# A change to a kernel

A Trainium2 kernel in raw Bass. Each change is traced through the code before it is run; then its result is given, and at the end why.

## The inputs

From the reference program:

~~~python
kernel_name = 'mk_perceiver_d2_seqx_r4_699a8a'
~~~

The reference program's inputs, by name, type and shape:

~~~text
x: float32 [16, 64, 256]
ctx_1024: float32 [16, 1024, 256]
fside_BxS2_0: float32 [16, 1024]
mask_BxS2_bf0: bool [16, 1024]
mask_BxS2_bk0: bool [16, 1024]
L0_xattn_Wq: float32 [256, 256]
L0_xattn_bq: float32 [256]
L0_xattn_Wkv: float32 [256, 512]
L0_xattn_bkv: float32 [512]
L0_xattn_Wout: float32 [256, 256]
L0_xattn_bout: float32 [256]
L0_attn_Wq: float32 [256, 256]
L0_attn_bq: float32 [256]
L0_attn_Wk: float32 [256, 256]
L0_attn_bk: float32 [256]
L0_attn_Wv: float32 [256, 256]
L0_attn_bv: float32 [256]
L0_ffn_w_router: float32 [256, 8]
L0_ffn_w1: float32 [8, 256, 1024]
L0_ffn_w2: float32 [8, 1024, 256]
L0_ffn_bias: float32 [1, 1, 256]
L1_xattn_Wq_w: float32 [256, 256]
L1_xattn_Wq_b: float32 [256]
L1_xattn_Wkv_w: float32 [512, 256]
L1_xattn_Wkv_b: float32 [512]
L1_xattn_out_w: float32 [256, 256]
L1_xattn_out_b: float32 [256]
L1_attn_w_qkv: float32 [256, 768]
L1_attn_w_proj: float32 [256, 256]
L1_attn_b_proj: float32 [256]
L1_ffn_w_gate: float32 [704, 256]
L1_ffn_w_up: float32 [704, 256]
L1_ffn_w_down: float32 [256, 704]
~~~

## The kernel

This version passes the check below. Parts that the changes do not touch are left out, as marked.

~~~python
from contextlib import ExitStack
import numpy as np
import concourse.bass as bass
from concourse import mybir
ALU = mybir.AluOpType
ACT = mybir.ActivationFunctionType
F32 = mybir.dt.float32
F32R = mybir.dt.float32r
U32 = mybir.dt.uint32
U8 = mybir.dt.uint8
AX = mybir.AxisListType.X
P = 128
B, S, D = 16, 64, 256
S2 = 1024
H, HD = 16, 16
T = B * S
NT = T // P
G = D // P
HG = H // G
# ... lines 20 to 35 left out
    def __init__(self, eng, sem, base=0):
        self.eng, self.sem, self.base, self.n = eng, sem, base, 0
# ... lines 38 to 53 left out
def normalize_block(nc, tag, moments, x, xn, xnT, ident, by_position=False):
    with ExitStack() as ctx:
        sb = lambda n, s: ctx.enter_context(nc.sbuf_tensor(f"{tag}_{n}", s, F32))
        sem = lambda n: ctx.enter_context(nc.semaphore(f"{tag}_{n}"))
        rstd, shifted, power = sb("rstd", [P, NT]), sb("shifted", [P, NT]), sb("power", [P, NT])
# ... lines 59 to 61 left out
        block = ctx.enter_context(nc.Block())
        @block.vector
        def _(dve):
            c = Chain(dve, stat_step)
            c.add(dve.memset(power[:, :], -0.5))
            c.add(dve.tensor_scalar(shifted[:, :], moments[:, :, 1], EPS, None, ALU.add))
            dve.wait_ge(rooted, 1)
            for i in range(NT):
                dve.tensor_scalar(xn[:, i, :], x[:, i, :], moments[:, i, 0:1], rstd[:, i:i + 1],
                                  ALU.subtract, ALU.mult).then_inc(normed, 1)
        @block.gpsimd
        def _(pool):
            pool.wait_ge(stat_step, 2)
            pool.tensor_tensor(rstd[:, :], shifted[:, :], power[:, :], ALU.pow).then_inc(rooted, 1)
        @block.tensor
        def _(pe):
            for i in range(NT):
# ... lines 79 to 81 left out
                for g in range(G):
                    at = (g * 2 + i % 2) * P
# ... lines 84 to 87 left out
        def _(act):
            for j in range(NT // 2):
                act.wait_ge(turned, j + 1)
                out, turned_ = xnT[:, :, j * 2 * P:(j + 1) * 2 * P], ps[j % 2][:, :].rearrange("p (g t) -> p g t", g=G)
                if by_position:
                    batches = 2 * P // S
# ... lines 94 to 100 stand in the diff
        psum = lambda n, s: ctx.enter_context(nc.psum_tensor(f"{tag}_{n}", s, F32))
        raw = sb("raw", [P, G, S2])
        ctx_hi, ctx_lo = ([sb(f"ctx_{k}{i}", [P, G, S2], F32R) for i in range(2)] for k in ("hi", "lo"))
        bias_sb = [sb(f"bias{i}", [P, S2]) for i in range(2)]
        key_hi, key_lo = (sb(f"key_{k}", [P, G, S2], F32R) for k in ("hi", "lo"))
        keys = sb("keys", [STACK, PAIRS, S2], F32R)
        value = [sb(f"value{i}", [P, KT_TILES, D]) for i in range(2)]
        stacked_q = sb("stacked_q", [STACK, PAIRS, S])
        qbd = [sb(f"qbd{i}", [STACK, PAIRS, 2, S], F32R) for i in range(2)]
        negated = [sb(f"negated{i}", [P, S2]) for i in range(2)]
        prob = [sb(f"prob{i}", [P, S2]) for i in range(2)]
        probT = sb("probT", [P, PAIRS // G, KT_TILES, P])
        negmax, total, inverse = sb("negmax", [P, 2]), sb("total", [P, 2]), sb("inverse", [P, 2])
        half = sb("half", [P, S])
# ... lines 115 to 118 left out
        shifted, power = sb("shifted", [P, NT]), sb("power", [P, NT])
        xn_flat = probT[:, 0:2, :, :].rearrange("p a k q -> p (a k q)")
        xn = xn_flat.rearrange("p (i d) -> p i d", i=NT)
        xnT = probT[:, 2:4, :, :].rearrange("p a k q -> p (a k q)").rearrange("p (g t) -> p g t", g=G)
        q_whole = [prob[i][:, 0:512] for i in range(2)]
        q_hi, q_lo = (lambda g, at: negated[g][:, at]), (lambda g, at: xn_flat[:, g * T + at.start:g * T + at.stop])
        ps_s = [psum(f"scores{i}", [P, S2]) for i in range(2)]
        ps_t = [psum(f"turn{i}", [P, 4 * P]) for i in range(2)]
        ps_o, ps_p = psum("out", [P, 512]), psum("proj", [P, 512])
# ... lines 128 to 135 left out
        qbd_ready, scores_ready, max_ready = sem("qbd_ready"), sem("scores_ready"), sem("max_ready")
        exp_done, inverse_ready, prob_ready = sem("exp_done"), sem("inverse_ready"), sem("prob_ready")
        turn_ready, turn_copied_a, turn_copied_v = sem("turn_ready"), sem("turn_copied_a"), sem("turn_copied_v")
        half_weighed = sem("half_weighed")
        pv_done, half_ready, out_copied = sem("pv_done"), sem("half_ready"), sem("out_copied")
        block = ctx.enter_context(nc.Block())
# ... lines 142 to 171 left out
        def _(sp):
# ... lines 173 to 201 left out
            for c in range(T // 512):
                sp.wait_ge(q_step, 3 * G * (c + 1))
                at = slice(c * 512, (c + 1) * 512)
                for g in range(G):
                    sp.dma_start(q_rows[0, g * P:(g + 1) * P, at], q_hi(g, at)).then_inc(q_stored, 16)
                    sp.dma_start(q_rows[1, g * P:(g + 1) * P, at], q_lo(g, at)).then_inc(q_stored, 16)
# ... lines 208 to 214 left out
                for n in range(4 * g, 4 * g + 4):
                    load_keys(n)
# ... lines 217 to 225 stand in the diff
                for n in range(4 * g, 4 * g + 4):
                    sp.wait_ge(scores_ready, 8 * b + n + 1)
                    load_keys(n)
            def body(b, par):
                if not in_last(b, 1):
                    next_keys(b, 0)
                if not in_last(b, 2):
                    sp.wait_ge(qbd_ready, G * b + 2 * G)
# ... lines 234 to 378 left out
            def invert(b, n):
                s = 8 * b + n
                dve.wait_ge(exp_done, s + 1)
                if not (is_first(b) and n < 2):
                    dve.wait_ge(prob_ready, s - 1)
                dve.reciprocal(inverse[:, n % 2:n % 2 + 1], total[:, n % 2:n % 2 + 1]).then_inc(inverse_ready, 1)
            def copy_turn(b, n):
                s = 8 * b + n
                g, j = n // 4, n % 4
                dve.wait_ge(turn_ready, 2 * s + 2)
                if j == 0 and not (is_first(b) and g == 0):
                    dve.wait_ge(pv_done, 2 * b + g)
                dve.tensor_copy(probT[:, j, 4:8, :], ps_t[1][:, :].rearrange("p (k q) -> p k q", k=4)
                                ).then_inc(turn_copied_v, 1)
            def copy_out(b, g):
                dve.wait_ge(pv_done, 2 * b + g + 1)
                dve.tensor_scalar(half[:, :], ps_o[:, 0:S], half_mask[:, 0:1], bv[:, g:g + 1],
                                  ALU.mult, ALU.add).then_inc(half_ready, 1)
                dve.wait_ge(half_ready, 2 * b + g + 1)
                dve.scalar_tensor_tensor(out=oT[:, g, bass.ds(b * S, S)], in0=ps_o[:, S:2 * S],
                                         scalar=half_mask[:, 1:2], in1=half[:, :],
                                         op0=ALU.mult, op1=ALU.add).then_inc(out_copied, 1)
# ... lines 401 to 474 left out
            def copy_turn(b, n):
                s = 8 * b + n
                g, j = n // 4, n % 4
                act.wait_ge(turn_ready, 2 * s + 1)
                if j == 0 and not (is_first(b) and g == 0):
                    act.wait_ge(half_weighed, 2 * b + g)
                act.copy(probT[:, j, 0:4, :], ps_t[0][:, :].rearrange("p (k q) -> p k q", k=4)
                         ).then_inc(turn_copied_a, 1)
# ... lines 483 to 527 left out
            def divide(b, n):
                pool.wait_ge(inverse_ready, 8 * b + n + 1)
                pool.nop(nofuse=True)
                pool.tensor_scalar(prob[n % 2][:, :], prob[n % 2][:, :], inverse[:, n % 2:n % 2 + 1], 1.0,
                                   ALU.mult, ALU.mult).then_inc(prob_ready, 1)
# ... lines 533 to 552 left out
def project_block(nc, tag, aT, w, b_row, x, moments, loads):
    with ExitStack() as ctx:
        ps = [ctx.enter_context(nc.psum_tensor(f"{tag}_y{i}", [P, D], F32)) for i in range(2)]
        stats = ctx.enter_context(nc.sbuf_tensor(f"{tag}_stats", [P, NT, 6], F32))
        ready, biased, added, seen, loaded = (ctx.enter_context(nc.semaphore(f"{tag}_y_{n}"))
                                              for n in ("ready", "biased", "added", "seen", "loaded"))
        block = ctx.enter_context(nc.Block())
        @block.sync
        def _(sp):
            for out, in_ in loads:
                sp.dma_start(out, in_).then_inc(loaded, 16)
            sp.wait_ge(loaded, 16 * len(loads))
        @block.gpsimd
        def _(pool):
            for i in range(NT):
                pool.tensor_tensor(x[:, i, :], x[:, i, :], b_row, ALU.add).then_inc(biased, 1)
        @block.tensor
        def _(pe):
            for i in range(NT):
                if i >= 2:
                    pe.wait_ge(added, i - 1)
                for k in range(G):
                    last = pe.matmul(ps[i % 2][:, :], aT[:, k, i * P:(i + 1) * P], w[:, k, :],
                                     start=(k == 0), stop=(k == G - 1))
                last.then_inc(ready, 1)
        @block.vector
        def _(dve):
            for i in range(NT):
                dve.wait_ge(ready, i + 1)
                dve.wait_ge(biased, i + 1)
                dve.tensor_tensor(x[:, i, :], x[:, i, :], ps[i % 2][:, :], ALU.add).then_inc(added, 1)
# ... lines 584 to 590 stand in the diff
        qk = [sb(f"qk{i}", [P, 2, H, HD]) for i in range(2)]
        straight, swapped = sb("straight", [P, 2, H, HD]), sb("swapped", [P, 2, H, HD])
        roped = [sb(f"roped{i}", [P, 2 * D]) for i in range(2)]
        ps_qk = [ctx.enter_context(nc.psum_tensor(f"{tag}_qk_ps{i}", [P, 2 * D], F32)) for i in range(2)]
        ps_v = [ctx.enter_context(nc.psum_tensor(f"{tag}_v_ps{i}", [P, D], F32)) for i in range(2)]
# ... lines 596 to 602 stand in the diff
                pe.wait_ge(summed, i + 1)
                if i >= 2:
                    pe.wait_ge(turn_copied, i - 1)
                for c in range(4):
                    last = pe.transpose(ps_t[i % 2][:, c * P:(c + 1) * P], roped[i % 2][:, c * P:(c + 1) * P], ident)
                last.then_inc(turned, 1)
# ... lines 609 to 615 stand in the diff
                for k in range(G):
                    last = pe.matmul(ps_v[i % 2][:, :], xnT[:, k, i * P:(i + 1) * P], wqkv[:, k, 2 * D:3 * D],
# ... lines 618 to 623 left out
        def _(act):
            def copy_turn(i):
                act.wait_ge(turned, i + 1)
                act.copy(qkT[:, :, i * P:(i + 1) * P], ps_t[i % 2][:, :].rearrange("p (c t) -> p c t", c=4)
                         ).then_inc(turn_copied, 1)
# ... lines 629 to 635 stand in the diff
        @block.vector
        def _(dve):
            for i in range(NT):
                x = qk[i % 2]
                flat = x[:, :, :, :].rearrange("p c h d -> p (c h d)")
                dve.wait_ge(projected, i + 1)
                if b_row is None:
                    dve.tensor_copy(flat, ps_qk[i % 2][:, :]).then_inc(qk_copied, 1)
                else:
                    dve.tensor_tensor(flat, ps_qk[i % 2][:, :], b_row[:, 0:2 * D], ALU.add).then_inc(qk_copied, 1)
                    dve.tensor_tensor(value[:, i, :], ps_v[i % 2][:, :], b_row[:, 2 * D:3 * D], ALU.add
                                      ).then_inc(v_copied, 1)
# ... lines 648 to 650 left out
                wide = lambda t, n: t.unsqueeze(2).to_broadcast([P, 2, H, n])
                dve.tensor_tensor(straight[:, :, :, :], x[:, :, :, :], wide(cos[:, :, :], HD), ALU.mult
                                  ).then_inc(rotated, 1)
                for a in range(2):
                    mine = slice(a * 8, a * 8 + 8) if halves else slice(a, HD, 2)
                    other = slice(8 - a * 8, 16 - a * 8) if halves else slice(1 - a, HD, 2)
                    dve.tensor_tensor(swapped[:, :, :, mine], x[:, :, :, other], wide(sin[:, :, mine], HD // 2),
                                      ALU.mult).then_inc(rotated, 1)
                dve.wait_ge(rotated, 3 * i + 3)
                if i >= 2:
# ... lines 661 to 830 stand in the diff
        ready = ctx.enter_context(nc.semaphore(f"{tag}_b_ready"))
        added, seen = (ctx.enter_context(nc.semaphore(f"{tag}_b_{n}")) for n in ("added", "seen"))
        stats = ctx.enter_context(nc.sbuf_tensor(f"{tag}_stats", [P, NT, 6], F32))
        loaded = ctx.enter_context(nc.semaphore(f"{tag}_b_loaded"))
        block = ctx.enter_context(nc.Block())
        @block.sync
        def _(sp):
            for out, in_ in loads:
                sp.dma_start(out, in_).then_inc(loaded, 16)
            sp.wait_ge(loaded, 16 * len(loads))
        @block.tensor
        def _(pe):
            for i in range(NT):
                if i >= 2:
                    pe.wait_ge(added, i - 1)
                for g in range(G):
                    last = pe.transpose(ps[i % 2][:, g * P:(g + 1) * P], aT[:, g, i * P:(i + 1) * P], ident)
                last.then_inc(ready, 1)
        @block.vector
        def _(dve):
            for i in range(NT):
                dve.wait_ge(ready, i + 1)
                dve.tensor_tensor(x[:, i, :], x[:, i, :], ps[i % 2][:, :], ALU.add).then_inc(added, 1)
                take_moments(dve, i, x, stats, moments, added, seen)
            take_moments(dve, NT, x, stats, moments, added, seen)
            dve.wait_ge(seen, 2 * NT)
def route_block(nc, tag, xn, xnT, w_router, rank_from, before, all_ones, places, columns, ids, weight, gather_at, scatter_at,
                stored_rows, loads):
    with ExitStack() as ctx:
        sb = lambda n, s, d=F32: ctx.enter_context(nc.sbuf_tensor(f"{tag}_{n}", s, d))
        sem = lambda n: ctx.enter_context(nc.semaphore(f"{tag}_{n}"))
        logit, score, rest, same, key = (sb(n, [P, NT, E]) for n in ("logit", "score", "rest", "same", "key"))
        chosen = [sb(f"chosen{k}", [P, NT, E]) for k in range(2)]
        either, earlier, fits, row = (sb(n, [P, NT, E]) for n in ("either", "earlier", "fits", "row"))
        top, best, total = sb("top", [P, NT]), sb("best", [P, NT]), sb("total", [P, NT])
        at, ok, spill = sb("at", [P, NT, 2]), sb("ok", [P, NT, 2]), sb("spill", [P, NT, 2])
# ... lines 867 to 873 left out
        logits_ready, shifted, exp_done, step = sem("logits_ready"), sem("shifted"), sem("exp_done"), sem("step")
        counted, ranks_ready, marked, table_ready = sem("counted"), sem("ranks_ready"), sem("marked"), sem("table_ready")
        loaded, rows_stored = sem("loaded"), sem("rows_stored")
        block = ctx.enter_context(nc.Block())
        wide = lambda t: t.unsqueeze(2).to_broadcast([P, NT, E])
        @block.sync
        def _(sp):
            sp.dma_start(stored_rows.rearrange("(i p) d -> p i d", p=P), xn[:, :, :]).then_inc(rows_stored, 16)
            for out, in_ in loads:
                sp.dma_start(out, in_).then_inc(loaded, 16)
            sp.wait_ge(rows_stored, 16)
            sp.wait_ge(loaded, 16 * len(loads))
# ... lines 886 to 900 left out
        def _(act):
            act.wait_ge(shifted, 1)
            act.activation(score[:, :, :], logit[:, :, :], ACT.Exp).then_inc(exp_done, 1)
# ... lines 904 to 961 left out
    loads = [(t[e][:, :, :], w[e].rearrange("(c p) d -> p c d", p=P)) for e in range(2) for t, w in ((up, w1), (down, w2))]
# ... lines 963 to 965 left out
        sb = lambda n, s, d=F32: ctx.enter_context(nc.sbuf_tensor(f"{tag}_{n}", s, d))
        sem = lambda n: ctx.enter_context(nc.semaphore(f"{tag}_{n}"))
        psum = lambda n, s: ctx.enter_context(nc.psum_tensor(f"{tag}_{n}", s, F32))
        CT, FT = CAPACITY // P, FF // P
        rows = [sb(f"rows{i}", [P, CT, D]) for i in range(3)]
# ... lines 971 to 974 left out
        ps_t, ps_h, ps_y = psum("t", [P, G, CAPACITY]), [psum(f"h{i}", [P, CAPACITY]) for i in range(3)], [psum(f"y{i}", [P, D]) for i in range(2)]
# ... lines 976 to 979 left out
        turned, turn_copied, hidden_ready, gelu_done = sem("turned"), sem("turn_copied"), sem("hidden_ready"), sem("gelu_done")
# ... lines 981 to 983 left out
        block = ctx.enter_context(nc.Block())
# ... lines 985 to 1061 left out
            def copy_turn(e):
                dve.wait_ge(turned, e + 1)
                dve.tensor_copy(rowsT[e % 2][:, :, :], ps_t[:, :, :]).then_inc(turn_copied, 1)
# ... lines 1065 to 1110 left out
        blocks = width // HD
        self.peak, self.scale, self.inverse = (sb(f"{tag}_{n}", [P, blocks]) for n in ("peak", "scale", "inverse"))
        self.v, self.power, self.sum = (sb(f"{tag}_{n}", [P, width]) for n in ("v", "power", "sum"))
    def run(self, dve, c, out, x, rows=P):
        n = x.shape[-1]
        blocks = n // HD
# ... lines 1117 to 1119 left out
        wide = lambda t: t[r, 0:blocks].unsqueeze(2).to_broadcast([rows, blocks, HD])
        v, power, total = cut(self.v), cut(self.power), cut(self.sum)
        peak, scale, inverse = (q[r, 0:blocks] for q in (self.peak, self.scale, self.inverse))
        c.link(dve.tensor_reduce(peak, by_block(x), AX, ALU.max, apply_absolute_value=True))
# ... lines 1124 to 1164 left out
        sb = lambda n, s: ctx.enter_context(nc.sbuf_tensor(f"{tag}_{n}", s, F32))
        sem = lambda n: ctx.enter_context(nc.semaphore(f"{tag}_{n}"))
        psum = lambda n, s: ctx.enter_context(nc.psum_tensor(f"{tag}_{n}", s, F32))
# ... lines 1168 to 1174 left out
        ps_t, ps_y, ps_x = psum("t", [P, 8, P]), psum("y", [P, D]), psum("x", [P, G, 2 * P])
        tokens_quantized, tokens_turned, tokens_copied = (sem(f"tokens_{n}") for n in ("quantized", "turned", "copied"))
        gate_ready, up_ready, silu_done, gated = sem("gate_ready"), sem("up_ready"), sem("silu_done"), sem("gated")
        step, quantized, turned, turn_copied = sem("step"), sem("quantized"), sem("turned"), sem("turn_copied")
        down_ready, added, stored = sem("down_ready"), sem("added"), sem("stored")
        block = ctx.enter_context(nc.Block())
# ... lines 1181 to 1225 left out
            def copy_turn(i):
                act.wait_ge(turned, i + 1)
                if i >= 2:
                    act.wait_ge(down_ready, i - 1)
                act.copy(hiddenT[i % 2][:, 0:KC - 1, :], ps_t[:, 0:KC - 1, :])
                m = tails[-1][1]
                act.copy(hiddenT[i % 2][0:m, KC - 1, :], ps_t[0:m, KC - 1, :]).then_inc(turn_copied, 1)
# ... lines 1233 to 1277 left out
        def _(sp):
            for i in range(NT):
                sp.wait_ge(added, i + 1)
                sp.dma_start(out.rearrange("(i p) d -> i p d", p=P)[i], x[:, i, :]).then_inc(stored, 16)
            sp.wait_ge(stored, 16 * NT)
def start_block(nc, tag, loads, looked_away, looked_at, side, rows_out):
    with ExitStack() as ctx:
        sb = lambda n, d: ctx.enter_context(nc.sbuf_tensor(f"{tag}_{n}", [B, S2], d))
        sem = lambda n: ctx.enter_context(nc.semaphore(f"{tag}_{n}"))
        away, at, side_sb, row0, row1 = sb("away", U8), sb("at", U8), sb("side", F32), sb("row0", F32), sb("row1", F32)
        masks_loaded, loaded, step, stored = sem("masks_loaded"), sem("loaded"), sem("step"), sem("stored")
        block = ctx.enter_context(nc.Block())
        @block.vector
        def _(dve):
            dve.wait_ge(masks_loaded, 48)
            dve.tensor_scalar(row0[:, :], away[:, :], -MASKED, None, ALU.mult).then_inc(step, 1)
            dve.tensor_scalar(row1[:, :], at[:, :], -1.0, MASKED, ALU.add, ALU.mult).then_inc(step, 1)
            dve.wait_ge(step, 2)
            dve.tensor_tensor(row1[:, :], row1[:, :], side_sb[:, :], ALU.add).then_inc(step, 1)
        @block.sync
        def _(sp):
# ... lines 1299 to 1305 left out
            sp.wait_ge(loaded, 16 * len(loads))
            sp.wait_ge(stored, 32)
def recycle_semaphores(nc):
    used = sorted(nc.released_uncleared_semaphores)
    with nc.Block() as block:
        @block.gpsimd
        def _(pool):
            first = 0
            for i in range(1, len(used) + 1):
                if i == len(used) or used[i] != used[i - 1] + 1:
                    pool.sem_clear(range(used[first], used[i - 1] + 1))
                    first = i
def perceiver(nc, io, out):
    with ExitStack() as ctx:
        scope = [ctx]
        def sb(name, shape, dt=F32):
            return scope[-1].enter_context(nc.sbuf_tensor(name, shape, dt))
        dram = lambda n, s: nc.dram_tensor(n, s, F32).ap()
# ... lines 1324 to 1330 stand in the diff
        zeroed = ctx.enter_context(nc.semaphore("zeroed"))
        fp4_stored = dram("gate_up_stored", [P, G, 2 * GU]), dram("down_stored", [GU, D])
        eye = ident[:, :]
        def cross(n):
            with ExitStack() as own:
                scope.append(own)
                wo, bo = sb(f"cross{n}_wo_sb", [P, G, D]), sb(f"cross{n}_bo_sb", [P, D])
                w = {k: by_rows(f"cross{n}_{k}") for k in ("wq", "wk", "wv")}
# ... lines 1339 to 1346 stand in the diff
        def attend(n, finish_last):
            with ExitStack() as own:
# ... lines 1349 to 1361 stand in the diff
                    loads.append((last[:, :, :], by_rows("self1_wp")))
# ... lines 1363 to 1371 stand in the diff
                else:
                    gated(lambda loads: project_block(nc, "self1_proj", oT, last, rows[:, :], x, moments, loads))
                scope.pop()
        def experts(finish_last):
            with ExitStack() as own:
                scope.append(own)
                w_router, rank_from = sb("w_router_sb", [P, G, E]), sb("rank_from_sb", [P, NT, E])
                xn, xnT = sb("moe_xn", [P, NT, D]), sb("moe_xnT", [P, G, T])
                before, all_ones, b_row = sb("before_sb", [P, P]), sb("ones_sb", [P, P]), sb("moe_b_sb", [P, D])
# ... lines 1381 to 1394 left out
        def gated(finish_last):
            with ExitStack() as own:
# ... lines 1397 to 1399 left out
                xn, xnT = sb("gated_xn", [P, NT, D]), sb("gated_xnT", [P, G, T])
# ... lines 1401 to 1403 left out
                             (downT[0:left, whole, :], fp4_stored[1][whole * P:])])
                normalize_block(nc, "gated_norm", moments, x, xn, xnT, eye)
# ... lines 1406 to 1412 stand in the diff
        cross(1)
def constants():
    p = np.arange(P)
    f = np.float32
# ... lines 1417 to 1422 left out
    for n, angle in enumerate((angle0, angle1)):
        c, s = np.cos(angle.astype(np.float64)), np.sin(angle.astype(np.float64))
        if n == 0:
            c, s = np.concatenate([c, c], 1), np.concatenate([-s, s], 1)
        else:
            c, s = np.repeat(c, 2, 1), np.stack([-s, s], -1).reshape(P, HD)
        for k, scale in enumerate((QSCALE, 1.0)):
# ... lines 1430 to 1441 stand in the diff
        "all_ones": np.ones((P, P), f),
        "places": np.tile(np.arange(P, dtype=f), (P, 1)),
        "columns": np.tile(np.arange(SLOT_COLUMNS + 1, dtype=f) * P, (P, 1)),
# ... lines 1445 to 1477 left out
    io = {k[3:]: nc.dram_tensor(k, v.shape, mybir.dt.from_np(v.dtype), kind="ExternalInput").ap()
          for k, v in arrays.items()}
# ... lines 1480 to 1483 left out
~~~

## The check

Each version is built for the chip and then run in the instruction-level simulator with its race detector on. The run must end, and the outputs must be finite and agree with the reference within bounds. A version can fail by a data race, a semaphore race, a deadlock, NaN or inf, wrong values, a read of memory that it has not written, or a refusal by the build. The simulator fills memory that was never written with NaN and refuses most reads of bytes that still belong to an earlier tile.

## Change 1, to the kernel above

~~~diff
--- before.py
+++ after.py
@@ -94,7 +94,7 @@
                     out = xnT[:, :, :].rearrange("p g (s b) -> p g b s", b=B)[:, :, j * batches:(j + 1) * batches, :]
                     turned_ = turned_.rearrange("p g (b s) -> p g b s", s=S)
                 act.copy(out, turned_).then_inc(copied, 1)
-def cross_block(nc, tag, ctxT, bias_rows, w, rows, q_rows, x, half_mask, ident, oT, zero=None):
+def cross_block(nc, tag, ctxT, bias_rows, w, rows, q_rows, x, half_mask, ident, oT):
     with ExitStack() as ctx:
         sb = lambda n, s, d=F32: ctx.enter_context(nc.sbuf_tensor(f"{tag}_{n}", s, d))
         sem = lambda n: ctx.enter_context(nc.semaphore(f"{tag}_{n}"))
@@ -217,9 +217,6 @@
             sp.wait_ge(q_stored, 32 * G * T // 512)
             sp.wait_ge(qbd_ready, G)
             load_queries(1)
-            if zero is not None:
-                out, in_, zeroed = zero
-                sp.dma_start(out, in_).then_inc(zeroed, 16)
             def next_keys(b, g):
                 sp.wait_ge(key_lo_done, 4 * b + 6 + 2 * g)
                 sp.nop(nofuse=True)
@@ -584,7 +581,7 @@
                 take_moments(dve, i, x, stats, moments, added, seen)
             take_moments(dve, NT, x, stats, moments, added, seen)
             dve.wait_ge(seen, 2 * NT)
-def rope_block(nc, tag, xnT, wqkv, b_row, cos, sin, halves, ident, qkT, value):
+def rope_block(nc, tag, xnT, wqkv, b_row, cos, sin, halves, ident, qkT, value, zero=None):
     with ExitStack() as ctx:
         sb = lambda n, s: ctx.enter_context(nc.sbuf_tensor(f"{tag}_{n}", s, F32))
         sem = lambda n: ctx.enter_context(nc.semaphore(f"{tag}_{n}"))
@@ -596,7 +593,18 @@
         ps_t = [ctx.enter_context(nc.psum_tensor(f"{tag}_t_ps{i}", [P, 2 * D], F32)) for i in range(2)]
         projected, qk_copied, v_copied = sem("projected"), sem("qk_copied"), sem("v_copied")
         rotated, summed, turned, turn_copied = sem("rotated"), sem("summed"), sem("turned"), sem("turn_copied")
+        cleared = sem("cleared")
         block = ctx.enter_context(nc.Block())
+        @block.sync
+        def _(sp):
+            if zero is not None:
+                out, in_, zeroed = zero
+                sp.dma_start(out, in_).then_inc(zeroed, 16)
+        @block.gpsimd
+        def _(pool):
+            if b_row is None:
+                for parity in range(2):
+                    pool.memset(value[parity][:, :, :], 0.0).then_inc(cleared, 1)
         @block.tensor
         def _(pe):
             def turn(i):
@@ -609,7 +617,7 @@
             for i in range(NT):
                 if i >= 2:
                     pe.wait_ge(qk_copied, i - 1)
-                    pe.wait_ge(v_copied, i - 1)
+                    pe.wait_ge(v_copied, (2 if b_row is None else 1) * (i - 1))
                 for k in range(G):
                     pe.matmul(ps_qk[i % 2][:, :], xnT[:, k, i * P:(i + 1) * P], wqkv[:, k, 0:2 * D],
                               start=(k == 0), stop=(k == G - 1))
@@ -629,7 +637,10 @@
             for i in range(NT):
                 if b_row is None:
                     act.wait_ge(projected, i + 1)
-                    act.copy(value[:, i, :], ps_v[i % 2][:, :]).then_inc(v_copied, 1)
+                    act.wait_ge(cleared, 2)
+                    for parity in range(2):
+                        own = lambda t: t.rearrange("p (h e) -> p h e", e=2 * HD)[:, :, parity * HD:(parity + 1) * HD]
+                        act.copy(own(value[parity][:, i, :]), own(ps_v[i % 2][:, :])).then_inc(v_copied, 1)
                 if i:
                     copy_turn(i - 1)
             copy_turn(NT - 1)
@@ -661,170 +672,200 @@
                     dve.wait_ge(turned, i - 1)
                 dve.tensor_tensor(roped[i % 2][:, :], straight[:, :, :, :].rearrange("p c h d -> p (c h d)"),
                                   swapped[:, :, :, :].rearrange("p c h d -> p (c h d)"), ALU.add).then_inc(summed, 1)
-def self_block(nc, tag, qkT, value, queries, causal, plus_one, head_mask, unit_mask, half_mask, ident, oT,
-               by_position=False):
+def self_block(nc, tag, qkT, value, queries, causal, plus_one, quarter_mask, half_mask, ident, oT):
     with ExitStack() as ctx:
         sb = lambda n, s: ctx.enter_context(nc.sbuf_tensor(f"{tag}_{n}", s, F32))
         sem = lambda n: ctx.enter_context(nc.semaphore(f"{tag}_{n}"))
         psum = lambda n, s: ctx.enter_context(nc.psum_tensor(f"{tag}_{n}", s, F32))
-        units = side_by_side = P // queries
-        rounds = HG // side_by_side
-        M = units * rounds
-        qbd = [sb(f"qbd{i}", [P, units, HG, queries]) for i in range(2)]
+        units = P // queries
+        by_position = queries == B
+        spread_heads = 4 if by_position else 2
+        rows_of = spread_heads * HD
+        M = G * units * (1 if by_position else 4)
+        blocks = M * queries // P
+        qbd = [sb(f"qbd{i}", [P, G, units, spread_heads, queries]) for i in range(2)]
         looked = [sb(f"looked{i}", [P, M, queries]) for i in range(2)]
-        prob = [sb(f"prob{i}", [P, rounds, units, queries]) for i in range(2)]
-        probT = [sb(f"probT{i}", [P, HG, units, queries]) for i in range(2)]
-        top, total, inverse = (sb(n, [P, 2, M]) for n in ("top", "total", "inverse"))
-        half = sb("half", [P, P])
-        ps_s = [psum(f"s{i}", [P, M * P]) for i in range(2)]
-        own = [bass.AP(tensor=t, offset=0, ap=[[M * P, P], [units * P, rounds], [P + queries, units], [1, queries]])
-               for t in ps_s]
-        ps_t = [psum(f"t{i}", [P, HG, queries]) for i in range(2)]
-        ps_o = [psum(f"o{i}", [P, 2 * P]) for i in range(2)]
+        prob = [sb(f"prob{i}", [P, M, queries]) for i in range(3)]
+        probT = [sb(f"probT{i}", [P, G, HG, 2, B] if by_position else [P, blocks, 2, S]) for i in range(2)]
+        top, total, inverse = sb("top", [P, 2, M]), sb("total", [P, 2, M]), sb("inverse", [P, 2, M])
+        half = sb("half", [P, G, P])
+        BANK = 512
+        if by_position:
+            ps_s, ps_t, ps_o = psum("s", [P, 2, M, queries]), psum("t", [P, blocks, P]), psum("o", [P, 4, BANK])
+            seen_of = lambda a: ps_s[:, a, :, :]
+            out_of = lambda a: ps_o[:, :, a * 2 * G * 32:(a + 1) * 2 * G * 32].rearrange("p t (g h c) -> p t g h c", g=G, h=2)
+        else:
+            ps_s, ps_t, ps_o = psum("s", [P, 4, BANK]), psum("t", [P, blocks, P]), psum("o", [P, units, BANK])
+            seen_of = lambda a: ps_s[:, :, a * BANK // 2:(a + 1) * BANK // 2].rearrange("p r (m k) -> p r m k", k=S)
+            out_of = lambda a: ps_o[:, :, a * G * S:(a + 1) * G * S].rearrange("p u (g q) -> p u g q", g=G)
         qbd_ready, scores_ready, cut_done, max_done = sem("qbd_ready"), sem("scores_ready"), sem("cut_done"), sem("max_done")
         shifted, exp_done, sum_done, one_done = sem("shifted"), sem("exp_done"), sem("sum_done"), sem("one_done")
-        inverse_ready, prob_ready, turn_ready, spread_done = sem("inverse_ready"), sem("prob_ready"), sem("turn_ready"), sem("spread_done")
+        inverse_ready, prob_ready, turn_ready, turn_copied = sem("inverse_ready"), sem("prob_ready"), sem("turn_ready"), sem("turn_copied")
         pv_done, half_ready, out_copied = sem("pv_done"), sem("half_ready"), sem("out_copied")
         block = ctx.enter_context(nc.Block())
-        steps = 2 * NT
         @block.tensor
         def _(pe):
-            def scores(s):
-                i, g = s // 2, s % 2
-                pe.wait_ge(qbd_ready, s + 1)
-                if s >= 2:
-                    pe.wait_ge(shifted, s - 1)
-                for u in range(units):
-                    for j in range(rounds):
-                        m = j * units + u
-                        last = pe.matmul(ps_s[s % 2][:, m * P:(m + 1) * P],
-                                         qbd[s % 2][:, u, j * side_by_side:(j + 1) * side_by_side, :],
-                                         qkT[:, G + g, i * P:(i + 1) * P],
-                                         start=True, stop=True)
+            def scores(i):
+                a = i % 2
+                pe.wait_ge(qbd_ready, G * (i + 1))
+                if i >= 2:
+                    pe.wait_ge(shifted, i - 1)
+                for g in range(G):
+                    for u in range(units):
+                        keys = slice(i * P + u * queries, i * P + (u + 1) * queries)
+                        for r in range(P // rows_of):
+                            rows = slice(r * rows_of, (r + 1) * rows_of)
+                            out = seen_of(a)[rows, g * units + u, :] if by_position else seen_of(a)[:, r, g * units + u, :]
+                            last = pe.matmul(out, qbd[a][rows, g, u, :, :], qkT[rows, G + g, keys], start=True, stop=True)
                 last.then_inc(scores_ready, 1)
-            def turn(s):
-                pe.wait_ge(prob_ready, s + 1)
-                if s >= 2:
-                    pe.wait_ge(spread_done, s - 1)
-                for j in range(rounds):
-                    at = slice(j * side_by_side, (j + 1) * side_by_side)
-                    last = pe.transpose(ps_t[s % 2][:, at, :], prob[s % 2][:, j, :, :].rearrange("p u q -> p (u q)"), ident)
+            def turn(i):
+                pe.wait_ge(prob_ready, i + 1)
+                if i:
+                    pe.wait_ge(turn_copied, i)
+                flat = prob[i % 3][:, :, :].rearrange("p m k -> p (m k)")
+                for n in range(blocks):
+                    last = pe.transpose(ps_t[:, n, :], flat[:, n * P:(n + 1) * P], ident)
                 last.then_inc(turn_ready, 1)
-            def weigh(s):
-                i, g = s // 2, s % 2
-                pe.wait_ge(spread_done, s + 1)
-                if s >= 2:
-                    pe.wait_ge(out_copied, s - 1)
-                for j in range(4):
-                    last = pe.matmul(ps_o[s % 2][32 * j:32 * j + 32, :],
-                                     value[:, i, g * P + 32 * j:g * P + 32 * j + 32],
-                                     probT[s % 2][:, 2 * j:2 * j + 2, :, :], start=True, stop=True)
+            def weigh(i):
+                a = i % 2
+                pe.wait_ge(turn_copied, i + 1)
+                if i >= 2:
+                    pe.wait_ge(out_copied, i - 1)
+                for g in range(G):
+                    if by_position:
+                        for t in range(4):
+                            for r in range(4):
+                                tokens, own = slice(32 * t, 32 * t + 32), slice(32 * r, 32 * r + 32)
+                                last = pe.matmul(out_of(a)[own, t, g, :, :], value[tokens, i, g * P + 32 * r:g * P + 32 * r + 32],
+                                                 probT[a][tokens, g, 2 * r:2 * r + 2, :, :], start=True, stop=True)
+                    else:
+                        for parity in range(2):
+                            for u in range(units):
+                                for r in range(4):
+                                    tokens, own = slice(S * u, S * u + S), slice(32 * r, 32 * r + 32)
+                                    last = pe.matmul(out_of(a)[own, u, g, :],
+                                                     value[parity][tokens, i, g * P + 32 * r:g * P + 32 * r + 32],
+                                                     probT[a][tokens, r * G + g, parity, :], start=(parity == 0), stop=(parity == 1))
                 last.then_inc(pv_done, 1)
             scores(0)
-            for s in range(steps + 3):
-                if 2 <= s < steps + 2:
-                    turn(s - 2)
-                if s + 1 < steps:
-                    scores(s + 1)
-                if s >= 3:
-                    weigh(s - 3)
+            for i in range(NT + 3):
+                if 2 <= i < NT + 2:
+                    turn(i - 2)
+                if i + 1 < NT:
+                    scores(i + 1)
+                if i >= 3:
+                    weigh(i - 3)
         @block.vector
         def _(dve):
-            def shift(s):
-                a = s % 2
-                four = lambda t: t.rearrange("p (j u) q -> p j u q", j=rounds)
-                wide = four(top[:, a, :].unsqueeze(2).to_broadcast([P, M, queries]))
-                scores = own[a]
-                dve.wait_ge(scores_ready, s + 1)
-                if s >= 2:
-                    dve.wait_ge(exp_done, s - 1)
+            if by_position:
+                wide = lambda t: t.unsqueeze(2).to_broadcast([P, M, queries])
+                like = lambda t: t
+            else:
+                wide = lambda t: t.rearrange("p (r m) -> p r m", r=4).unsqueeze(3).to_broadcast([P, 4, M // 4, queries])
+                like = lambda t: t.rearrange("p (r m) k -> p r m k", r=4)
+            def shift(i):
+                a = i % 2
+                seen = seen_of(a)
+                dve.wait_ge(scores_ready, i + 1)
+                if i >= 2:
+                    dve.wait_ge(exp_done, i - 1)
                 if causal is not None:
-                    scores = four(looked[a][:, :, :])
-                    dve.tensor_tensor(scores, own[a], four(causal.unsqueeze(1).to_broadcast([P, M, queries])), ALU.add
+                    seen = looked[a][:, :, :]
+                    dve.tensor_tensor(seen, seen_of(a), causal.unsqueeze(1).to_broadcast([P, M, queries]), ALU.add
                                       ).then_inc(cut_done, 1)
-                    dve.wait_ge(cut_done, s + 1)
-                dve.tensor_reduce(four(top[:, a, :].unsqueeze(2))[:, :, :, 0], scores, AX, ALU.max).then_inc(max_done, 1)
-                dve.wait_ge(max_done, s + 1)
-                dve.tensor_tensor(four(looked[a][:, :, :]), scores, wide, ALU.subtract).then_inc(shifted, 1)
-            def invert(s):
-                a = s % 2
-                dve.wait_ge(exp_done, s + 1)
-                dve.tensor_reduce(total[:, a, :], prob[a][:, :, :, :].rearrange("p j u q -> p (j u) q"), AX, ALU.add
-                                  ).then_inc(sum_done, 1)
-                dve.wait_ge(sum_done, s + 1)
+                    dve.wait_ge(cut_done, i + 1)
+                dve.tensor_reduce(like(top[:, a, :].unsqueeze(2))[..., 0], seen, AX, ALU.max).then_inc(max_done, 1)
+                dve.wait_ge(max_done, i + 1)
+                dve.tensor_tensor(like(looked[a][:, :, :]), seen, wide(top[:, a, :]), ALU.subtract).then_inc(shifted, 1)
+            def invert(i):
+                a = i % 2
+                dve.wait_ge(exp_done, i + 1)
+                dve.tensor_reduce(total[:, a, :], prob[i % 3][:, :, :], AX, ALU.add).then_inc(sum_done, 1)
+                dve.wait_ge(sum_done, i + 1)
                 if plus_one:
                     dve.tensor_scalar(total[:, a, :], total[:, a, :], 1.0, None, ALU.add).then_inc(one_done, 1)
-                    dve.wait_ge(one_done, s + 1)
-                if s >= 2:
-                    dve.wait_ge(prob_ready, s - 1)
+                    dve.wait_ge(one_done, i + 1)
+                if i >= 2:
+                    dve.wait_ge(prob_ready, i - 1)
                 dve.reciprocal(inverse[:, a, :], total[:, a, :]).then_inc(inverse_ready, 1)
-            def spread(s):
-                a = s % 2
-                dve.wait_ge(turn_ready, s + 1)
-                if s >= 2:
-                    dve.wait_ge(pv_done, s - 1)
-                dve.tensor_tensor(probT[a][:, :, :, :],
-                                  ps_t[a][:, :, :].unsqueeze(2).to_broadcast([P, HG, units, queries]),
-                                  unit_mask[:, :].unsqueeze(1).unsqueeze(3).to_broadcast([P, HG, units, queries]),
-                                  ALU.mult).then_inc(spread_done, 1)
-            def copy_out(s):
-                i, g, a = s // 2, s % 2, s % 2
-                dve.wait_ge(half_ready, s + 1)
-                out, product, first = oT[:, g, i * P:(i + 1) * P], ps_o[a][:, P:2 * P], half[:, :]
+            def spread(i):
+                dve.wait_ge(turn_ready, i + 1)
+                if i >= 2:
+                    dve.wait_ge(pv_done, i - 1)
+                for g in range(G):
+                    ins = dve.tensor_tensor(probT[i % 2][:, g, :, :, :],
+                                            ps_t[:, g, :].rearrange("p (h q) -> p h q", h=HG).unsqueeze(2).to_broadcast([P, HG, 2, B]),
+                                            half_mask[:, :].unsqueeze(1).unsqueeze(3).to_broadcast([P, HG, 2, B]), ALU.mult)
+                ins.then_inc(turn_copied, 1)
+            def copy_out(i):
+                dve.wait_ge(half_ready, i + 1)
+                for g in range(G):
+                    out = oT[:, g, :].rearrange("p (b s) -> p s b", b=B)[:, i * S // NT:(i + 1) * S // NT, :].rearrange(
+                        "p (t s) b -> p t s b", t=4)
+                    product = out_of(i % 2)[:, :, g, 1, :].rearrange("p t (s b) -> p t s b", b=B)
+                    first = half[:, g, :].rearrange("p (t s b) -> p t s b", t=4, b=B)
+                    ins = dve.scalar_tensor_tensor(out=out, in0=product, scalar=half_mask[:, 1:2], in1=first,
+                                                   op0=ALU.mult, op1=ALU.add)
+                ins.then_inc(out_copied, 1)
+            for i in range(NT + 3):
+                if i < NT:
+                    shift(i)
+                if 1 <= i <= NT:
+                    invert(i - 1)
                 if by_position:
-                    out = oT[:, g, :].rearrange("p (b s) -> p s b", b=B)[:, i * S // NT:(i + 1) * S // NT, :]
-                    product, first = (t.rearrange("p (s b) -> p s b", b=B) for t in (product, first))
-                dve.scalar_tensor_tensor(out=out, in0=product, scalar=half_mask[:, 1:2], in1=first,
-                                         op0=ALU.mult, op1=ALU.add).then_inc(out_copied, 1)
-            for s in range(steps + 3):
-                if s < steps:
-                    shift(s)
-                if 1 <= s <= steps:
-                    invert(s - 1)
-                if 2 <= s < steps + 2:
-                    spread(s - 2)
-                if s >= 3:
-                    copy_out(s - 3)
+                    if 2 <= i < NT + 2:
+                        spread(i - 2)
+                    if i >= 3:
+                        copy_out(i - 3)
         @block.scalar
         def _(act):
-            def first_half(s):
-                act.wait_ge(pv_done, s + 1)
-                if s:
-                    act.wait_ge(out_copied, s)
-                act.activation(half[:, :], ps_o[s % 2][:, 0:P], ACT.Copy, scale=half_mask[:, 0:1]).then_inc(half_ready, 1)
-            for s in range(steps + 3):
-                if s >= 3:
-                    first_half(s - 3)
-                if s >= steps:
-                    continue
-                act.wait_ge(shifted, s + 1)
-                if s >= 2:
-                    act.wait_ge(turn_ready, s - 1)
-                act.activation(prob[s % 2][:, :, :, :].rearrange("p j u q -> p (j u) q"), looked[s % 2][:, :, :], ACT.Exp
-                               ).then_inc(exp_done, 1)
+            def first_half(i):
+                act.wait_ge(pv_done, i + 1)
+                if i:
+                    act.wait_ge(out_copied, i)
+                act.activation(half[:, :, :].rearrange("p g (t c) -> p t g c", t=4), out_of(i % 2)[:, :, :, 0, :], ACT.Copy,
+                               scale=half_mask[:, 0:1]).then_inc(half_ready, 1)
+            def copy_turn(i):
+                act.wait_ge(turn_ready, i + 1)
+                if i >= 2:
+                    act.wait_ge(pv_done, i - 1)
+                act.copy(probT[i % 2][:, :, :, :].rearrange("p n a q -> p n (a q)"), ps_t[:, :, :]).then_inc(turn_copied, 1)
+            def copy_out(i):
+                act.wait_ge(pv_done, i + 1)
+                act.copy(oT[:, :, i * P:(i + 1) * P].rearrange("p g (u q) -> p u g q", u=units), out_of(i % 2)).then_inc(out_copied, 1)
+            for i in range(NT + 3):
+                if i < NT:
+                    act.wait_ge(shifted, i + 1)
+                    if i >= 3:
+                        act.wait_ge(turn_ready, i - 2)
+                    act.activation(prob[i % 3][:, :, :], looked[i % 2][:, :, :], ACT.Exp).then_inc(exp_done, 1)
+                if not by_position and 2 <= i < NT + 2:
+                    copy_turn(i - 2)
+                if i >= 3:
+                    (first_half if by_position else copy_out)(i - 3)
         @block.gpsimd
         def _(pool):
-            def spread_queries(s):
-                i, g = s // 2, s % 2
-                if s >= 2:
-                    pool.wait_ge(scores_ready, s - 1)
-                pool.tensor_tensor(qbd[s % 2][:, :, :, :],
-                                   qkT[:, g, i * P:(i + 1) * P].rearrange("p (u q) -> p u q", u=units).unsqueeze(2)
-                                   .to_broadcast([P, units, HG, queries]),
-                                   head_mask[:, :].unsqueeze(1).unsqueeze(3).to_broadcast([P, units, HG, queries]),
-                                   ALU.mult).then_inc(qbd_ready, 1)
-            def divide(s):
-                a = s % 2
-                flat = prob[a][:, :, :, :].rearrange("p j u q -> p (j u) q")
-                pool.wait_ge(inverse_ready, s + 1)
-                pool.tensor_tensor(flat, flat, inverse[:, a, :].unsqueeze(2).to_broadcast([P, M, queries]), ALU.mult
+            mask = quarter_mask if by_position else half_mask
+            def spread_queries(i):
+                if i >= 2:
+                    pool.wait_ge(scores_ready, i - 1)
+                shape = [P, units, spread_heads, queries]
+                for g in range(G):
+                    pool.tensor_tensor(qbd[i % 2][:, g, :, :, :],
+                                       qkT[:, g, i * P:(i + 1) * P].rearrange("p (u q) -> p u q", u=units).unsqueeze(2)
+                                       .to_broadcast(shape), mask[:, :].unsqueeze(1).unsqueeze(3).to_broadcast(shape),
+                                       ALU.mult).then_inc(qbd_ready, 1)
+            def divide(i):
+                pool.wait_ge(inverse_ready, i + 1)
+                pool.tensor_tensor(prob[i % 3][:, :, :], prob[i % 3][:, :, :],
+                                   inverse[:, i % 2, :].unsqueeze(2).to_broadcast([P, M, queries]), ALU.mult
                                    ).then_inc(prob_ready, 1)
             spread_queries(0)
             spread_queries(1)
-            for s in range(steps):
-                if s + 2 < steps:
-                    spread_queries(s + 2)
-                divide(s)
+            for i in range(NT):
+                if i + 2 < NT:
+                    spread_queries(i + 2)
+                divide(i)
 def add_turned_block(nc, tag, aT, ident, x, moments, loads):
     with ExitStack() as ctx:
         ps = [ctx.enter_context(nc.psum_tensor(f"{tag}_b{i}", [P, D], F32)) for i in range(2)]
@@ -1324,7 +1365,7 @@
         wide = lambda name: io[name].to_broadcast([P, io[name].shape[-1]])
         by_rows = lambda name: io[name].rearrange("(g p) d -> p g d", p=P)
         x, oT = sb("x", [P, NT, D]), sb("oT", [P, G, T])
-        ident, head_mask, half_mask = sb("ident", [P, P]), sb("head_mask", [P, HG]), sb("half_mask", [P, 2])
+        ident, half_mask = sb("ident", [P, P]), sb("half_mask", [P, 2])
         moments = sb("moments", [P, NT, 2])
         bias_rows = [dram(f"bias_rows{i}", [B, S2]) for i in range(2)]
         stored_rows, results = dram("stored_rows", [T, D]), dram("results", [2 * T, D])
@@ -1339,8 +1380,7 @@
                 w.update({k: io[f"cross{n}_{k}"] for k in ("bq", "bk", "bv")})
                 cross_block(nc, f"cross{n}", io["ctxT"], bias_rows[n], w,
                             [(wo[:, :, :], by_rows(f"cross{n}_wo")), (bo[:, :], wide(f"cross{n}_bo"))],
-                            dram(f"q_rows{n}", [2, D, T]), x, half_mask, eye, oT,
-                            (results, io["zero_row"].to_broadcast([2 * T, D]), zeroed) if n == 0 else None)
+                            dram(f"q_rows{n}", [2, D, T]), x, half_mask, eye, oT)
                 recycle_semaphores(nc)
                 attend(n, lambda loads: project_block(nc, f"cross{n}_proj", oT, wo, bo[:, :], x, moments, loads))
                 scope.pop()
@@ -1349,13 +1389,15 @@
                 scope.append(own)
                 wqkv, tables = sb(f"self{n}_w", [P, G, 3 * D]), sb(f"self{n}_tables", [P, 2, 2, HD])
                 causal = sb("causal_sb", [P, B]) if n == 0 else None
-                unit_mask = sb(f"unit_mask{n}_sb", [P, P // (B if n == 0 else S)])
+                quarter_mask = sb("quarter_mask_sb", [P, 4]) if n == 0 else None
                 xn, xnT = sb(f"self{n}_xn", [P, NT, D]), sb(f"self{n}_xnT", [P, G, T])
-                qkT, value = sb(f"self{n}_qkT", [P, 4, T]), sb(f"self{n}_value", [P, NT, D])
+                qkT = sb(f"self{n}_qkT", [P, 4, T])
+                value = sb("self0_value", [P, NT, D]) if n == 0 else [sb(f"self1_value{i}", [P, NT, D]) for i in range(2)]
                 rows = sb(f"self{n}_row", [P, 3 * D if n == 0 else D])
                 loads = [(wqkv[:, :, :], by_rows(f"self{n}_wqkv")), (tables[:, :, :, :], io["tables"][:, n]),
-                         (unit_mask[:, :], io[f"unit_mask{n}"]), (rows[:, :], wide(f"self{n}_b"))]
+                         (rows[:, :], wide(f"self{n}_b"))]
                 if n == 0:
+                    loads.append((quarter_mask[:, :], io["quarter_mask"]))
                     loads.append((causal[:, :], io["causal"]))
                 else:
                     last = sb("self1_wp_sb", [P, G, D])
@@ -1363,9 +1405,9 @@
                 finish_last(loads)
                 normalize_block(nc, f"self{n}_norm", moments, x, xn, xnT, eye, n == 0)
                 rope_block(nc, f"self{n}_rope", xnT, wqkv, rows if n == 0 else None, tables[:, 0], tables[:, 1], n == 0,
-                           eye, qkT, value)
-                self_block(nc, f"self{n}_att", qkT, value, B if n == 0 else S,
-                           causal[:, :] if n == 0 else None, n == 0, head_mask, unit_mask, half_mask, eye, oT, n == 0)
+                           eye, qkT, value, (results, io["zero_row"].to_broadcast([2 * T, D]), zeroed) if n == 0 else None)
+                self_block(nc, f"self{n}_att", qkT, value, B if n == 0 else S, causal[:, :] if n == 0 else None, n == 0,
+                           quarter_mask, half_mask, eye, oT)
                 recycle_semaphores(nc)
                 if n == 0:
                     experts(lambda loads: add_turned_block(nc, "self0_add", oT, eye, x, moments, loads))
@@ -1406,7 +1448,7 @@
                 gated_block(nc, "gated", q, xn, xnT, gate_upT, downT, eye, x, out)
                 scope.pop()
         start_block(nc, "start", [(x[:, :, :], io["x"].rearrange("(i p) d -> p i d", p=P)), (eye, io["ident"]),
-                                  (head_mask[:, :], io["head_mask"]), (half_mask[:, :], io["half_mask"])],
+                                  (half_mask[:, :], io["half_mask"])],
                     io["looked_away"], io["looked_at"], io["side"], bias_rows)
         cross(0)
         recycle_semaphores(nc)
@@ -1430,12 +1472,10 @@
             tables[:, n, 0, k], tables[:, n, 1, k] = c * scale, s * scale
     return {
         "ident": np.eye(P, dtype=f),
-        "head_mask": (p[:, None] // HD == np.arange(HG)[None]).astype(f),
+        "quarter_mask": (p[:, None] // HD % 4 == np.arange(4)[None]).astype(f),
         "half_mask": np.stack([p // HD % 2 == 0, p // HD % 2 == 1], 1).astype(f),
         "tables": tables,
         "causal": np.where(np.arange(B)[None] <= p[:, None] % B, 0.0, -MASKED).astype(f),
-        "unit_mask0": (p[:, None] // B == np.arange(P // B)[None]).astype(f),
-        "unit_mask1": (p[:, None] // S == np.arange(P // S)[None]).astype(f),
         "rank_from": np.tile(E - np.arange(E, dtype=f), (P, NT, 1)),
         "before": (p[:, None] < p[None]).astype(f),
         "zero_row": np.zeros((1, D), f),
~~~

### Trace

1. Hunks in order.
- `cross_block` loses `zero` and its DMA on SP.
- `rope_block` gains `zero`, a `cleared` semaphore, a sync body with the zero DMA, and a pool memset of two `value` buffers for self1. ACT makes two strided copies per tile, and PE waits `2 * (i - 1)` on `v_copied`.
- `self_block` is rewritten. It takes 8 steps instead of 16, with both groups per step. `qbd`, `prob` (three buffers), `probT` and `half` get new shapes, and single PSUM tensors `s`, `t`, `o` are split by parity `a`. `turn_copied` replaces `spread_done`.
- `perceiver`, `start_block` and the constants drop `head_mask` and `unit_mask*`, and add `quarter_mask`. `value` becomes a list for n = 1.

2. Zero DMA. Does anything lose its source? `results`, `zero_row` and `zeroed` belong to the outer scope. The rope of n = 0 precedes `experts`, which uses `results`. The semaphore is not released there, so recycling does not clear it. The waiting line is left out, but the increment stays one of 16. This hunk holds.

3. Masks. `quarter_mask` is loaded for n = 0 in `loads` and is None for n = 1, where `mask = quarter_mask if by_position else half_mask` picks `half_mask`. Each has a writer, since `start_block` still loads `half_mask`.

4. Rope for n = 1. Pool adds 2 to `cleared`, and ACT waits for 2 before its first write. `own` picks 8 runs of 16 columns at offset 0 or 16 in each 32. `v_copied` rises by 2 per tile. PE at i = 2 waits for 2, at i = 7 for 12, which means tiles 0 to 5 are copied. Each value buffer therefore holds zeros in the other parity's heads. The n = 0 path keeps one increment per tile.

5. Shapes, self0. units = 8, spread_heads = 4, rows_of = 64, M = 16, blocks = 2. Scores use K = 64, 64 stationary columns and 16 keys, and land at partitions 64r. Partition is head * 16 + query, matching `causal`, which uses p % 16. The transpose gives token u * 16 + k on partitions. `probT` is masked by the parity of u. `weigh` contracts 32 tokens (two positions) into 64 columns, (2 heads, 2 positions, 16). `first_half` and `copy_out` select the head by `half_mask`, and the output position is i * 8 + 2t + s. The values are right.

6. Shapes, self1. units = 2, rows_of = 32, M = 16, blocks = 8. m = r * 4 + g * 2 + u, so block n = 2r + g, which is the `r * G + g` that `weigh` reads. The parity sum puts head 2r in the low 16 rows and head 2r + 1 in the high 16. These values are right too.

7. Does a start flag clear an open group? For one g, parity 0 starts once in each (bank u, quadrant r), and parity 1 adds to the same 64 columns. g = 1 starts only after g = 0 has finished. The Trainium skill's PSUM page states that a first matmul clears bits over bank and quadrant; no partial sum is open there. Row tiles in self1 scores go to bank r, and in self1 `weigh` to bank u. In self0 `weigh` they go to different t. Self0 scores use different quadrants.

8. Space in PSUM. Self0 is 2 KiB + 1 KiB + 8 KiB. Self1 is 8 + 4 + 4 = 16 KiB, exactly 8 banks. SBUF grows by 8 KiB for `value`. Its total cannot be formed from the printed lines.

9. Buffer reuse. `exp(i)` writes `prob[i % 3]` after `turn_ready >= i - 2`, so turn(i-3) is done. `inverse[i % 2]` waits `prob_ready >= i - 1`. `total` in self1: reduce(7) rewrites the half that reciprocal(5) read. invert(6) already waited `sum_done >= 7`, raised by an instruction behind reciprocal(5) on the strict FIFO DVE. `probT` waits `pv_done >= i - 1`, and `half` waits `out_copied >= i`. Each has its line.

10. Deadlock. PE: scores 0, 1, 2, then turn 0, scores 3, then turn 1, scores 4, weigh 0. turn(1) needs `turn_copied >= 1`, raised in iteration 2 by DVE (self0) or ACT (self1), which needs only turn 0. ACT exp(3) needs `turn_ready >= 1`. spread_queries(3) precedes divide(1) on Pool. The last trips (turn 7 at i = 9, weigh 7 at i = 10) find their increments. No cycle.

11. Are the two parities of the scores in separate banks? Self0: `psum("s", [P, 2, M, queries])` is 2 * 256 * 4 = 2048 bytes. That is one bank if aligned, with a = 0 in bytes 0-1023 and a = 1 in 1024-2047. Self1: `ps_s[:, :, a * BANK // 2:(a + 1) * BANK // 2]` puts both parities into each of the four banks. The removed code had `ps_s = [psum(f"s{i}", [P, M * P]) for i in range(2)]`, 4 KiB each, so two banks per parity.

12. Does a wait keep PE off while DVE reads? scores(1) waits only for `qbd_ready` 4. DVE shift(0) starts at `scores_ready` 1 and reads a = 0. PE writes a = 1 of the same banks, and nothing orders them. In the middle, scores(5) waits `shifted >= 4` (shifts 0 to 3), while shift(4) reads a = 0. The last pair is scores(7), waiting for `shifted` 6, beside shift(6). All quadrants are touched by both. The bytes differ, but the Trainium skill's PSUM page says two engines on one bank and quadrant collide whatever the columns, and asks for guards by bank.

13. Same question for `ps_o`. Parities are columns 0-127 and 128-255 of each 512-column bank. weigh(1) waits `out_copied >= 0`, so it never waits, while ACT reads parity 0 in `first_half(0)` or `copy_out(0)`. This is a second unordered pair in one bank. `ps_t` is safe within itself: turn(i) waits `turn_copied >= i`.

14. Weighing. Values, counts and waits by byte close. What stays open is PE writing a bank that DVE or ACT reads. It is met first in self0 at scores(1) against shift(0), and again in `ps_o`. If conflicts were counted only by bytes, this version would pass; the hardware rule is by bank and quadrant. The forecast is a PSUM bank conflict, reported as a race.

Verdict before the run: it fails with a data race (chance of passing: 45 in 100).

### Result

The version failed with a data race.

~~~text
PsumBankConflict: PSUM bank conflict (core 0): DVE READ(self0_att_s) and the earlier PE WRITE(self0_att_s) both use PSUM bank 0, partitions 0-31, and nothing orders them: the earlier instruction is PE instruction #3619 and engine DVE is only synchronized with PE instructions through #3608.
Prior Instruction I-4548 :  PE Matmult out=[dt.float32@self0_att_s_set+336:[[512, 64], [1, 16]]] in=[dt.float32@self0_qkT_set+2256:[[4096, 64], [1, 16]], dt.float32@self0_att_qbd1_set+320:[[1024, 64], [1, 64]]] start_tensor_calc=True stop_tensor_calc=True tile_size=(64, 64) tile_position=(0, 0) 
Current Instruction I-5078 : DVE TensorTensor wait:S[self0_att_scores_ready]>=1 out=[dt.float32@self0_att_looked0_set:[[256, 128], [1, 256]]] in=[dt.float32@self0_att_s_set:[[512, 128], [1, 256]], dt.float32@causal_sb_set:[[16, 128], [0, 16], [1, 16]]] op=AluOpType.add  update:S[self0_att_cut_done]++1
~~~

## Trying a fix

Steps 12 and 13 found this. In the message, PE's write at `self0_att_s_set+336` belongs to parity 1 and step u = 5 of `scores(1)`; DVE's read, gated by `scores_ready` >= 1, is parity 0 in `shift(0)`. `ps_o` repeats the slip.

~~~diff
--- before.py
+++ after.py
@@ -709,6 +709,6 @@
                 a = i % 2
                 pe.wait_ge(qbd_ready, G * (i + 1))
-                if i >= 2:
-                    pe.wait_ge(shifted, i - 1)
+                if i:
+                    pe.wait_ge(shifted, i)
                 for g in range(G):
                     for u in range(units):
@@ -730,6 +730,6 @@
                 a = i % 2
                 pe.wait_ge(turn_copied, i + 1)
-                if i >= 2:
-                    pe.wait_ge(out_copied, i - 1)
+                if i:
+                    pe.wait_ge(out_copied, i)
                 for g in range(G):
                     if by_position:
~~~

`scores(i)` now follows `shift(i - 1)`, and `weigh(i)` follows the last reader of output i - 1, so no parity of `s` or `o` is written beside a read. Space is unchanged. `shift(i)` needs only `scores(i)`, and `copy_out(i - 1)` precedes everything that needs `weigh(i)`, so the new waits close no cycle. The remaining risk is a later fault that this first stop hid, in self1 or after it; a pass is likely. Chance of passing: 84 in 100.

The patched version passed the check.

The run confirms that the patched version passes, though it was not run on a chip and neither wait was tested alone. Given the merged tensors the two waits cure the fault. They give up the overlap of `scores(i + 1)` with `shift(i)`, and of `weigh(i + 1)` with output i's readers. The forecast's "needs only `scores(i)`" is false: from i = 2 `shift(i)` also waits `exp_done` i - 1, which closes no cycle either.

## Why change 1 failed

The deciding rule, on the Trainium skill's PSUM page, is bank by 32-partition quadrant, not bytes. Before the change each parity had its own tensor: 4 KiB, two banks, for scores, and 1 KiB for `o`. A chip would be harmed whenever the two overlap: the page measured collisions at disjoint columns too, with error 1004 and mostly wrong data for the reader.

The trace in hindsight. The forecast was right. Steps 11 and 12 decided it, naming `scores(1)` against `shift(0)`, the pair in the message.

Step 13 is false in "`weigh(1)` waits `out_copied >= 0`, so it never waits": `if i >= 2` leaves that wait out at i = 1, and `weigh(1)` does wait `turn_copied` 2. Its conclusion stands. In self1 ACT issues `copy_turn(1)` before `copy_out(0)`; in self0 DVE's `spread(1)` does not wait for ACT's `first_half(0)`. The patched version closes this second pair with `pe.wait_ge(out_copied, i)` from i = 1. No run shows that pair failing.

Step 1 is false in one word: of `s`, `t` and `o`, only `s` and `o` are split by parity. `ps_t` is one buffer with no index `a`, which is why `turn(i)` waits for `turn_copied` i.

The result settles step 11's "if aligned" (bank 0) and step 14's doubt whether conflicts are counted by bytes. The SBUF total that step 8 left open fits: the patch changes no buffer, and the patched version builds.

To carry over. When separate PSUM double buffers are merged into one tensor, compute the bank of each half in bytes. Where both halves fall in one bank and quadrant, look for a wait that keeps one engine's access to one half off another engine's access to the other; here it was PE's write against a read by DVE or ACT.
